# Chunked weight loading, coarser TensorE waits, and a peeled, re-banked pipeline for the last two graphs

A Trainium2 kernel in raw Bass, reviewed for correctness before it was run.

## The reference

~~~python
import numpy as np
import jax
import jax.numpy as jnp
def _softmax(x, axis=-1):
    return jax.nn.softmax(x, axis=axis)
def _gelu(x):
    return jax.nn.gelu(x, approximate=True)
def _silu(x):
    return jax.nn.silu(x)
def _sigmoid(x):
    return jax.nn.sigmoid(x)
def _layernorm(x, axis=-1, eps=1e-5):
    m = jnp.mean(x, axis=axis, keepdims=True)
    v = jnp.var(x, axis=axis, keepdims=True)
    return (x - m) / jnp.sqrt(v + eps)
def _scatter_add(tgt, idx, src, axis=0):
    return tgt.at[idx].add(src)
def _segment_sum(src, seg, n):
    return jax.ops.segment_sum(src, seg, n)
kernel_name = 'mk_adj_seq_d1_adj_512_ac7c18'
def setup_inputs(seed: int = 0):
    np.random.seed(seed)
    _w = jnp.asarray
    def _rec_inputs():
        import jax
        import jax.numpy as jnp
        _gk = jax.random.key(seed)
        x = 7.22e-05 + 1 * jax.random.normal(jax.random.fold_in(_gk, 1), (32, 512, 512), jnp.float32)
        _w = (1.0 + jnp.arange(512, dtype=jnp.float32)) ** -0.5
        _w = _w / _w.mean()
        _pij = jnp.clip(0.0078125 * _w[:, None] * _w[None, :], 0.0, 1.0)
        _a = jax.random.uniform(jax.random.fold_in(_gk, 2), (32, 512, 512)) < _pij
        adj = _a.astype(jnp.int32)
        return x, adj
    x, adj = _rec_inputs()
    def _L0_gnn_setup():
        import jax, jax.numpy as jnp
        import numpy as np
        import math
        D = 512
        B, L = (8, 2048)
        EPS = 1e-05
        def layer_norm(y, gamma, beta):
            mu = jnp.mean(y, axis=-1, keepdims=True)
            var = jnp.mean(jnp.square(y - mu), axis=-1, keepdims=True)
            return (y - mu) * jax.lax.rsqrt(var + EPS) * gamma + beta
        key = jax.random.key(seed)
        ks = jax.random.split(key, 8)
        s = 1.0 / math.sqrt(D)
        x = jax.random.normal(ks[0], (B, L, D), dtype=jnp.float32)
        adj = jax.random.randint(ks[1], (B, L, L), 0, 2, dtype=jnp.int32)
        Wq = jax.random.normal(ks[2], (D, D), dtype=jnp.float32) * s
        Wk = jax.random.normal(ks[3], (D, D), dtype=jnp.float32) * s
        Wv = jax.random.normal(ks[4], (D, D), dtype=jnp.float32) * s
        Wo = jax.random.normal(ks[5], (D, D), dtype=jnp.float32) * s
        bo = jnp.zeros((D,), dtype=jnp.float32)
        gamma = jnp.ones((D,), dtype=jnp.float32)
        beta = jnp.zeros((D,), dtype=jnp.float32)
        return {'x': x, 'adj': adj, 'Wq': Wq, 'Wk': Wk, 'Wv': Wv, 'Wo': Wo, 'bo': bo, 'gamma': gamma, 'beta': beta}
    _L0_gnn_all = _L0_gnn_setup()
    _L0_gnn_in = {k: v for k, v in _L0_gnn_all.items() if k in ('Wq', 'Wk', 'Wv', 'Wo', 'bo', 'gamma', 'beta', )}
    del _L0_gnn_all
    return {
        "x": x,
        "adj": adj,
        "L0_gnn_Wq": _L0_gnn_in["Wq"],
        "L0_gnn_Wk": _L0_gnn_in["Wk"],
        "L0_gnn_Wv": _L0_gnn_in["Wv"],
        "L0_gnn_Wo": _L0_gnn_in["Wo"],
        "L0_gnn_bo": _L0_gnn_in["bo"],
        "L0_gnn_gamma": _L0_gnn_in["gamma"],
        "L0_gnn_beta": _L0_gnn_in["beta"],
    }
def reference(x, adj, L0_gnn_Wq, L0_gnn_Wk, L0_gnn_Wv, L0_gnn_Wo, L0_gnn_bo, L0_gnn_gamma, L0_gnn_beta):
    import jax
    import jax.numpy as jnp
    def _L0_gnn_ref(x, adj, Wq, Wk, Wv, Wo, bo, gamma, beta):
        import jax, jax.numpy as jnp
        import numpy as np
        import math
        D = 512
        B, L = (8, 2048)
        EPS = 1e-05
        def layer_norm(y, gamma, beta):
            mu = jnp.mean(y, axis=-1, keepdims=True)
            var = jnp.mean(jnp.square(y - mu), axis=-1, keepdims=True)
            return (y - mu) * jax.lax.rsqrt(var + EPS) * gamma + beta
        d_out = Wq.shape[1]
        scale = 1.0 / math.sqrt(d_out)
        Q = x @ Wq
        K = x @ Wk
        V = x @ Wv
        sc = jnp.einsum('bld,bmd->blm', Q, K) * scale
        mask = adj == 0
        sc = jnp.where(mask, -jnp.inf, sc)
        all_inf = jnp.all(mask, axis=-1, keepdims=True)
        sc = jnp.where(all_inf, 0.0, sc)
        w = jax.nn.softmax(sc, axis=-1)
        out = jnp.einsum('blm,bmd->bld', w, V)
        y = x + out @ Wo + bo
        return layer_norm(y, gamma, beta)
    x = _L0_gnn_ref(x, adj, L0_gnn_Wq, L0_gnn_Wk, L0_gnn_Wv, L0_gnn_Wo, L0_gnn_bo, L0_gnn_gamma, L0_gnn_beta)
    return x
_drawn_inputs = setup_inputs
def setup_inputs(seed=0):
    import zlib
    import numpy as np
    out = dict(_drawn_inputs(seed))
    spreads = {'L0_gnn_bo': (0.0, 0.1), 'L0_gnn_gamma': (1.0, 0.2), 'L0_gnn_beta': (0.0, 0.1)}
    factors = {}
    for name, (base, spread) in spreads.items():
        noise = np.random.default_rng([zlib.crc32(name.encode()), seed]).standard_normal(out[name].shape)
        drawn = base * np.exp(spread * noise) if base else spread * noise
        out[name] = jnp.asarray(drawn.astype(out[name].dtype))
    for name, factor in factors.items():
        out[name] = (out[name] * factor).astype(out[name].dtype)
    return out
~~~

## The kernel before

This version passed the check below.

~~~python
from contextlib import ExitStack
import concourse.bass as bass
from concourse import mybir
F32 = mybir.dt.float32
F32R = mybir.dt.float32r
I32 = mybir.dt.int32
ALU = mybir.AluOpType
ACT = mybir.ActivationFunctionType
P = 128
EPS = 1e-5
MASKED = -(2.0 ** 126)
def graph_attention(nc, xT, x, adj, wqT, wkT, wvT, wo, bo, gamma, beta, out):
    B, L, D = x.shape
    C = D // P
    R = L // P
    assert L == D and C == R and B % 2 == 0
    SCALE = float(D) ** -0.5
    STEPS = R
    x_rows = x.rearrange("b (i p) d -> b p i d", p=P)
    adj_rows = adj.rearrange("b (i p) m -> b p i m", p=P)
    out_rows = out.rearrange("b (i p) d -> b p i d", p=P)
    with ExitStack() as ctx:
        def sb(name, shape, dt=F32):
            return ctx.enter_context(nc.sbuf_tensor(name, shape, dt))
        def sem(name):
            return ctx.enter_context(nc.semaphore(name))
        def split_pair(name):
            return sb(name + "_hi", [P, C, D], F32R), sb(name + "_lo", [P, C, D], F32R)
        m_qk = split_pair("m_qk")
        m_vo = split_pair("m_vo")
        x_t = [split_pair(f"x_t{k}") for k in range(2)]
        q_t = split_pair("q_t")
        v = [split_pair(f"v{k}") for k in range(2)]
        p_t = split_pair("p_t")
        x_t_raw = sb("x_t_raw", [P, C, L])
        adj_raw = sb("adj_raw", [P, R, L], I32)
        mask_add = sb("mask_add", [P, R, L])
        probs = sb("probs", [P, R, L])
        resid = [sb(f"resid{k}", [P, R, D]) for k in range(2)]
        y = [sb(f"y{k}", [P, R, D]) for k in range(2)]
        gamma_bc = sb("gamma_bc", [P, D])
        beta_bc = sb("beta_bc", [P, D])
        bo_bc = sb("bo_bc", [P, D])
        ident = sb("ident", [P, P])
        neg_max = sb("neg_max", [P, 2, R])
        row_sum = sb("row_sum", [P, 2, R])
        row_inv = sb("row_inv", [P, 2, R])
        stats = sb("stats", [P, 2, R, 6])
        mean_var = sb("mean_var", [P, 2, R, 2])
        var_eps = sb("var_eps", [P, 2, R])
        rstd = sb("rstd", [P, 2, R])
        neg_mean_rstd = sb("neg_mean_rstd", [P, 2, R])
        neg_mean = sb("neg_mean", [P, 2, R])
        minus_half = sb("minus_half", [P, R])
        minus_one = sb("minus_one", [P, R])
        eps = sb("eps", [P, R])
        wait_slot = sb("wait_slot", [P, 2, R, 2])
        banks = [ctx.enter_context(nc.psum_tensor(f"bank{k}", [P, 512], F32)) for k in range(8)]
        w_loaded = [sem(f"w_loaded{k}") for k in range(4)]
        ln_loaded = sem("ln_loaded")
        xt_loaded = sem("xt_loaded")
        adj_loaded = sem("adj_loaded")
        x_loaded = sem("x_loaded")
        w_hi = sem("w_hi")
        w_lo = sem("w_lo")
        m_ps = sem("m_ps")
        m_hi = sem("m_hi")
        m_lo = sem("m_lo")
        xt_hi = sem("xt_hi")
        xt_lo = sem("xt_lo")
        q_ps = sem("q_ps")
        q_hi = sem("q_hi")
        q_lo = sem("q_lo")
        v_ps = sem("v_ps")
        v_hi = sem("v_hi")
        v_lo = sem("v_lo")
        s_ps = sem("s_ps")
        mask_ready = sem("mask_ready")
        masked = sem("masked")
        exp_done = sem("exp_done")
        pt_ps = sem("pt_ps")
        pt_hi = sem("pt_hi")
        pt_lo = sem("pt_lo")
        o_ps = sem("o_ps")
        inv_ready = sem("inv_ready")
        resid_ready = sem("resid_ready")
        y_ready = sem("y_ready")
        stats_ready = sem("stats_ready")
        moments_ready = sem("moments_ready")
        rstd_step = sem("rstd_step")
        z_ready = sem("z_ready")
        scaled = sem("scaled")
        out_ready = sem("out_ready")
        stored = sem("stored")
        ident_zero = sem("ident_zero")
        ident_ready = sem("ident_ready")
        const_ready = sem("const_ready")
        w_raw = [resid[0], resid[1], y[0], y[1]]
        w_src = [wqT, wkT, wvT, wo]
        w_part = [v[0], v[1], p_t, q_t]
        def half_of(group):
            return banks[4 * (group % 2):4 * (group % 2) + 4]
        block = ctx.enter_context(nc.Block())
        @block.sync
        def _(sp):
            def load_xt(b):
                sp.dma_start(x_t_raw[:], xT[b]).then_inc(xt_loaded, 16)
            def load_adj(b):
                sp.dma_start(adj_raw[:], adj_rows[b]).then_inc(adj_loaded, 16)
            def load_x(b, par):
                sp.dma_start(resid[par][:], x_rows[b]).then_inc(x_loaded, 16)
            def store(b, par, first=False):
                if not first:
                    sp.wait_ge(stored, 16 * b)
                sp.wait_ge(out_ready, STEPS * b + STEPS)
                sp.dma_start(out_rows[b], y[par][:]).then_inc(stored, 16)
            def graph(b, par, ahead=2, behind=True, second=False):
                if ahead >= 1:
                    sp.wait_ge(mask_ready, b + 1)
                    load_adj(b + 1)
                    sp.wait_ge(resid_ready, STEPS * b + STEPS)
                    if behind:
                        sp.wait_ge(y_ready, STEPS * b)
                    load_x(b + 1, 1 - par)
                if ahead >= 2:
                    sp.wait_ge(xt_lo, STEPS * b + 2 * STEPS)
                    load_xt(b + 2)
                if behind:
                    store(b - 1, 1 - par, first=second)
            for k in range(4):
                sp.dma_start(w_raw[k][:], w_src[k].rearrange("(c p) n -> p c n", p=P)).then_inc(w_loaded[k], 16)
                if k == 1:
                    load_xt(0)
            for row, tile in ((gamma, gamma_bc), (beta, beta_bc), (bo, bo_bc)):
                sp.dma_start(tile[:], row.rearrange("(a d) -> a d", a=1).broadcast_to([P, D])).then_inc(ln_loaded, 16)
            load_adj(0)
            sp.wait_ge(xt_lo, STEPS)
            load_xt(1)
            sp.wait_ge(w_lo, 4)
            load_x(0, 0)
            graph(0, 0, behind=False)
            graph(1, 1, second=True)
            with sp.Fori(2, B - 4, 2) as b:
                graph(b, 0)
                graph(b + 1, 1)
            graph(B - 4, 0)
            graph(B - 3, 1)
            graph(B - 2, 0, ahead=1)
            graph(B - 1, 1, ahead=0)
            store(B - 1, 1)
            sp.wait_ge(stored, 16 * B)
        @block.tensor
        def _(pe):
            def product(bank, a, a_cols, b, signal):
                (a_hi, a_lo), (b_hi, b_lo) = a, b
                for c in range(C):
                    pe.matmul(bank[:], a_hi[:, c, a_cols], b_hi[:, c, :], start=(c == 0), stop=False)
                    pe.matmul(bank[:], a_hi[:, c, a_cols], b_lo[:, c, :], start=False, stop=False)
                    last = pe.matmul(bank[:], a_lo[:, c, a_cols], b_hi[:, c, :], start=False, stop=(c == C - 1))
                last.then_inc(signal, 1)
            def cols(k):
                return slice(P * k, P * k + P)
            def scores(b, par, first):
                pe.wait_ge(q_lo, STEPS * b + STEPS)
                if not first:
                    pe.wait_ge(v_lo, STEPS * b + STEPS)
                for i in range(R):
                    product(half_of(par)[i], q_t, cols(i), x_t[par], s_ps)
            def queries(b, par, first=False):
                pe.wait_ge(xt_lo, STEPS * b + STEPS)
                if first:
                    pe.wait_ge(v_lo, STEPS)
                else:
                    pe.wait_ge(y_ready, STEPS * b - STEPS)
                for e in range(C):
                    product(half_of(par)[e], m_qk, cols(e), x_t[par], q_ps)
            def transposes(b, par):
                for i in range(R):
                    pe.wait_ge(exp_done, STEPS * b + i + 1)
                    for j in range(R):
                        last = pe.transpose(half_of(par)[i][:, cols(j)], probs[:, i, cols(j)], ident[:])
                    last.then_inc(pt_ps, 1)
            def values(b, par, half):
                for m in range(R):
                    if half == par:
                        pe.wait_ge(q_lo, STEPS * b + m + 1)
                    product(half_of(half)[m], x_t[par], cols(m), m_vo, v_ps)
            def attend(b, par):
                p_hi, p_lo = p_t
                v_hi_part, v_lo_part = v[par]
                for i in range(R):
                    pe.wait_ge(pt_lo, STEPS * b + i + 1)
                    bank = half_of(par)[i]
                    for j in range(R):
                        at = slice(P * j, P * j + P)
                        pe.matmul(bank[:], p_hi[:, i, at], v_hi_part[:, j, :], start=(j == 0), stop=False)
                        pe.matmul(bank[:], p_hi[:, i, at], v_lo_part[:, j, :], start=False, stop=False)
                        last = pe.matmul(bank[:], p_lo[:, i, at], v_hi_part[:, j, :], start=False, stop=(j == R - 1))
                    last.then_inc(o_ps, 1)
            pe.wait_ge(w_lo, 2)
            for d in range(C):
                product(half_of(0)[d], w_part[0], cols(d), w_part[1], m_ps)
            pe.wait_ge(w_lo, 4)
            for d in range(C):
                product(half_of(1)[d], w_part[2], cols(d), w_part[3], m_ps)
            pe.wait_ge(m_lo, C)
            pe.wait_ge(xt_lo, STEPS)
            for e in range(C):
                product(half_of(0)[e], m_qk, cols(e), x_t[0], q_ps)
            pe.wait_ge(m_lo, 2 * C)
            values(0, 0, 1)
            def graph(b, par, first=False, last=False):
                scores(b, par, first)
                if not last:
                    queries(b + 1, 1 - par, first=first)
                if first:
                    pe.wait_ge(ident_ready, 1)
                transposes(b, par)
                if not last:
                    values(b + 1, 1 - par, 1 - par)
                attend(b, par)
            graph(0, 0, first=True)
            with pe.Fori(1, B - 1, 2) as b:
                graph(b, 1)
                graph(b + 1, 0)
            graph(B - 1, 1, last=True)
        @block.scalar
        def _(act):
            def high(dst, src, signal):
                act.activation(dst, src, ACT.Copy).then_inc(signal, 1)
            def split_xt(b, par):
                act.wait_ge(xt_loaded, 16 * b + 16)
                for c in range(C):
                    high(x_t[par][0][:, c, :], x_t_raw[:, c, :], xt_hi)
            def exponentials(b, par, first=False):
                if not first:
                    act.wait_ge(pt_ps, STEPS * b)
                for i in range(R):
                    act.wait_ge(masked, STEPS * b + i + 1)
                    act.activation(probs[:, i, :], half_of(par)[i][:], ACT.Exp, bias=neg_max[:, par, i:i + 1],
                                   scale=-1.0, accum_out=row_sum[:, par, i:i + 1]).then_inc(exp_done, 1)
            def normalise(b, par):
                act.wait_ge(rstd_step, 4 * b + 4)
                for i in range(R):
                    act.activation(y[par][:, i, :], y[par][:, i, :], ACT.Identity,
                                   bias=neg_mean_rstd[:, par, i:i + 1], scale=rstd[:, par, i:i + 1]).then_inc(z_ready, 1)
            def high_q(b, par):
                for e in range(C):
                    act.wait_ge(q_ps, STEPS * b + e + 1)
                    high(q_t[0][:, e, :], half_of(par)[e][:], q_hi)
            def high_v(b, par, half):
                for m in range(R):
                    act.wait_ge(v_ps, STEPS * b + m + 1)
                    high(v[par][0][:, m, :], half_of(half)[m][:], v_hi)
            def high_pt(b, par):
                for i in range(R):
                    act.wait_ge(pt_ps, STEPS * b + i + 1)
                    high(p_t[0][:, i, :], half_of(par)[i][:], pt_hi)
            for k in range(2):
                act.wait_ge(w_loaded[k], 16)
                high(w_part[k][0][:], w_raw[k][:], w_hi)
            split_xt(0, 0)
            for k in range(2, 4):
                act.wait_ge(w_loaded[k], 16)
                high(w_part[k][0][:], w_raw[k][:], w_hi)
            for k, m in enumerate((m_qk, m_vo)):
                for d in range(C):
                    act.wait_ge(m_ps, C * k + d + 1)
                    high(m[0][:, d, :], half_of(k)[d][:], m_hi)
            high_q(0, 0)
            high_v(0, 0, 1)
            split_xt(1, 1)
            def graph(b, par, ahead=2, behind=True):
                exponentials(b, par, first=not behind)
                if behind:
                    normalise(b - 1, 1 - par)
                if ahead >= 1:
                    high_q(b + 1, 1 - par)
                if ahead >= 2:
                    act.wait_ge(s_ps, STEPS * b + STEPS)
                    split_xt(b + 2, par)
                high_pt(b, par)
                if ahead >= 1:
                    high_v(b + 1, 1 - par, 1 - par)
            graph(0, 0, behind=False)
            with act.Fori(1, B - 3, 2) as b:
                graph(b, 1)
                graph(b + 1, 0)
            graph(B - 3, 1)
            graph(B - 2, 0, ahead=1)
            graph(B - 1, 1, ahead=0)
            normalise(B - 1, 1)
        @block.vector
        def _(dve):
            def low(dst, src, high_part, signal):
                dve.tensor_tensor(dst, src, high_part.bitcast(F32), ALU.subtract).then_inc(signal, 1)
            def split_xt(b, par):
                for c in range(C):
                    dve.wait_ge(xt_hi, STEPS * b + c + 1)
                    low(x_t[par][1][:, c, :], x_t_raw[:, c, :], x_t[par][0][:, c, :], xt_lo)
            def additive_mask(b):
                dve.wait_ge(adj_loaded, 16 * b + 16)
                dve.tensor_scalar(mask_add[:], adj_raw[:], 0.0, MASKED, ALU.is_equal, ALU.mult).then_inc(mask_ready, 1)
            def hold_wait(par, i, use):
                dve.memset(wait_slot[:, par, i, use:use + 1], 0.0)
            def mask_scores(b, par, i):
                if i == 0:
                    dve.wait_ge(mask_ready, b + 1)
                dve.wait_ge(s_ps, STEPS * b + i + 1)
                hold_wait(par, i, 0)
                bank = half_of(par)[i]
                dve.tensor_tensor_reduce(bank[:], bank[:], mask_add[:, i, :], -SCALE, 3.0e38, ALU.add, ALU.min,
                                         neg_max[:, par, i:i + 1]).then_inc(masked, 1)
            def moments(b, par, i):
                dve.wait_ge(y_ready, STEPS * b + i + 1)
                dve.bn_stats(stats[:, par, i, :], y[par][:, i, :]).then_inc(stats_ready, 1)
                dve.wait_ge(stats_ready, STEPS * b + i + 1)
                hold_wait(par, i, 1)
                dve.bn_aggr(mean_var[:, par, i, :], stats[:, par, i, :]).then_inc(moments_ready, 1)
            def low_q(b, par):
                for e in range(C):
                    dve.wait_ge(q_hi, STEPS * b + e + 1)
                    low(q_t[1][:, e, :], half_of(par)[e][:], q_t[0][:, e, :], q_lo)
            def low_v(b, par, half):
                for m in range(R):
                    dve.wait_ge(v_hi, STEPS * b + m + 1)
                    low(v[par][1][:, m, :], half_of(half)[m][:], v[par][0][:, m, :], v_lo)
            def low_pt(b, par):
                for i in range(R):
                    dve.wait_ge(pt_hi, STEPS * b + i + 1)
                    low(p_t[1][:, i, :], half_of(par)[i][:], p_t[0][:, i, :], pt_lo)
            def outputs(b, par, reuse):
                dve.wait_ge(exp_done, STEPS * b + STEPS)
                dve.reciprocal(row_inv[:, par, :], row_sum[:, par, :]).then_inc(inv_ready, 1)
                dve.wait_ge(inv_ready, b + 1)
                dve.wait_ge(resid_ready, STEPS * b + STEPS)
                if reuse:
                    dve.wait_ge(stored, 16 * b - 16)
                for i in range(R):
                    dve.wait_ge(o_ps, STEPS * b + i + 1)
                    dve.scalar_tensor_tensor(y[par][:, i, :], half_of(par)[i][:], row_inv[:, par, i:i + 1],
                                             resid[par][:, i, :], ALU.mult, ALU.add).then_inc(y_ready, 1)
            for k in range(2):
                dve.wait_ge(w_hi, k + 1)
                low(w_part[k][1][:], w_raw[k][:], w_part[k][0][:], w_lo)
            split_xt(0, 0)
            for k in range(2, 4):
                dve.wait_ge(w_hi, k + 1)
                low(w_part[k][1][:], w_raw[k][:], w_part[k][0][:], w_lo)
            for k, m in enumerate((m_qk, m_vo)):
                for d in range(C):
                    dve.wait_ge(m_hi, C * k + d + 1)
                    low(m[1][:, d, :], half_of(k)[d][:], m[0][:, d, :], m_lo)
            additive_mask(0)
            low_q(0, 0)
            low_v(0, 0, 1)
            split_xt(1, 1)
            def graph(b, par, ahead=2, behind=True, reuse=True):
                for i in range(R):
                    mask_scores(b, par, i)
                    if behind:
                        moments(b - 1, 1 - par, i)
                if ahead >= 1:
                    low_q(b + 1, 1 - par)
                    additive_mask(b + 1)
                if ahead >= 2:
                    split_xt(b + 2, par)
                low_pt(b, par)
                if ahead >= 1:
                    low_v(b + 1, 1 - par, 1 - par)
                outputs(b, par, reuse)
            graph(0, 0, behind=False, reuse=False)
            graph(1, 1, reuse=False)
            with dve.Fori(2, B - 2, 2) as b:
                graph(b, 0)
                graph(b + 1, 1)
            graph(B - 2, 0, ahead=1)
            graph(B - 1, 1, ahead=0)
            for i in range(R):
                moments(B - 1, 1, i)
        @block.gpsimd
        def _(pool):
            pool.memset(minus_half[:], -0.5).then_inc(const_ready, 1)
            pool.memset(minus_one[:], -1.0).then_inc(const_ready, 1)
            pool.memset(eps[:], EPS).then_inc(const_ready, 1)
            pool.memset(ident[:], 0.0).then_inc(ident_zero, 1)
            pool.wait_ge(ident_zero, 1)
            pool.affine_select(out=ident[:], in_=ident[:], compare_op=ALU.not_equal, fill=1.0, base=0,
                               pattern=[[-1, P]], channel_multiplier=1).then_inc(ident_ready, 1)
            pool.wait_ge(const_ready, 3)
            pool.wait_ge(ln_loaded, 48)
            def residual(b, par):
                pool.wait_ge(x_loaded, 16 * b + 16)
                for i in range(R):
                    pool.tensor_tensor(resid[par][:, i, :], resid[par][:, i, :], bo_bc[:], ALU.add).then_inc(resid_ready, 1)
            def deviation(b, par):
                pool.wait_ge(moments_ready, STEPS * b + STEPS)
                pool.tensor_tensor(var_eps[:, par, :], mean_var[:, par, :, 1], eps[:], ALU.add).then_inc(rstd_step, 1)
                pool.wait_ge(rstd_step, 4 * b + 1)
                pool.tensor_tensor(rstd[:, par, :], var_eps[:, par, :], minus_half[:], ALU.pow).then_inc(rstd_step, 1)
                pool.tensor_tensor(neg_mean[:, par, :], mean_var[:, par, :, 0], minus_one[:], ALU.mult).then_inc(rstd_step, 1)
                pool.wait_ge(rstd_step, 4 * b + 3)
                pool.tensor_tensor(neg_mean_rstd[:, par, :], neg_mean[:, par, :], rstd[:, par, :], ALU.mult).then_inc(rstd_step, 1)
            def affine(b, par):
                for i in range(R):
                    pool.wait_ge(z_ready, STEPS * b + i + 1)
                    pool.tensor_tensor(y[par][:, i, :], y[par][:, i, :], gamma_bc[:], ALU.mult).then_inc(scaled, 1)
                for i in range(R):
                    pool.wait_ge(scaled, STEPS * b + i + 1)
                    pool.tensor_tensor(y[par][:, i, :], y[par][:, i, :], beta_bc[:], ALU.add).then_inc(out_ready, 1)
            residual(0, 0)
            with pool.Fori(0, B - 2, 2) as b:
                residual(b + 1, 1)
                deviation(b, 0)
                affine(b, 0)
                residual(b + 2, 0)
                deviation(b + 1, 1)
                affine(b + 1, 1)
            residual(B - 1, 1)
            deviation(B - 2, 0)
            affine(B - 2, 0)
            deviation(B - 1, 1)
            affine(B - 1, 1)
def kernel(x, adj, L0_gnn_Wq, L0_gnn_Wk, L0_gnn_Wv, L0_gnn_Wo, L0_gnn_bo, L0_gnn_gamma, L0_gnn_beta):
    import numpy as np
    import concourse.bacc as bacc
    from concourse.bass_utils import run_bass_kernel_spmd
    x = np.asarray(x)
    B, L, D = x.shape
    arrays = {
        "xT": np.ascontiguousarray(x.transpose(0, 2, 1).reshape(B, D // P, P, L).transpose(0, 2, 1, 3)),
        "x": np.ascontiguousarray(x),
        "adj": np.ascontiguousarray(np.asarray(adj)),
        "wqT": np.ascontiguousarray(np.asarray(L0_gnn_Wq).T),
        "wkT": np.ascontiguousarray(np.asarray(L0_gnn_Wk).T),
        "wvT": np.ascontiguousarray(np.asarray(L0_gnn_Wv).T),
        "wo": np.ascontiguousarray(np.asarray(L0_gnn_Wo)),
        "bo": np.ascontiguousarray(np.asarray(L0_gnn_bo)),
        "gamma": np.ascontiguousarray(np.asarray(L0_gnn_gamma)),
        "beta": np.ascontiguousarray(np.asarray(L0_gnn_beta)),
    }
    nc = bacc.Bacc("TRN2", target_bir_lowering=False, num_devices=1)
    args = [nc.dram_tensor(f"in_{n}", a.shape, mybir.dt.from_np(a.dtype), kind="ExternalInput").ap() for n, a in arrays.items()]
    out = nc.dram_tensor("out_y", x.shape, F32, kind="ExternalOutput").ap()
    graph_attention(nc, *args, out)
    r = run_bass_kernel_spmd(nc, [{f"in_{n}": a for n, a in arrays.items()}], core_ids=[0])
    return r.results[0]["out_y"]
~~~

## The change

The change shortens the start and the tail of the attention pipeline. Weights arrive in 128-row chunks, so the two weight products can begin on the first chunk, and steady-state TensorE waits are merged into fewer, coarser ones. The last two graphs are peeled so that attention and scores swap PSUM halves and overlap. The final layer norm runs chunk by chunk on VectorE and GpSimd, with one store per chunk.

~~~diff
--- before.py
+++ after.py
@@ -55,9 +55,9 @@
         minus_one = sb("minus_one", [P, R])
         eps = sb("eps", [P, R])
         wait_slot = sb("wait_slot", [P, 2, R, 2])
         banks = [ctx.enter_context(nc.psum_tensor(f"bank{k}", [P, 512], F32)) for k in range(8)]
-        w_loaded = [sem(f"w_loaded{k}") for k in range(4)]
+        w_loaded = [sem(f"w_loaded{k}") for k in range(2 * C)]
         ln_loaded = sem("ln_loaded")
         xt_loaded = sem("xt_loaded")
         adj_loaded = sem("adj_loaded")
         x_loaded = sem("x_loaded")
@@ -87,8 +87,13 @@
         y_ready = sem("y_ready")
         stats_ready = sem("stats_ready")
         moments_ready = sem("moments_ready")
         rstd_step = sem("rstd_step")
+        last_var = sem("last_var")
+        last_rstd = sem("last_rstd")
+        last_scaled = sem("last_scaled")
+        last_out = sem("last_out")
+        last_stored = sem("last_stored")
         z_ready = sem("z_ready")
         scaled = sem("scaled")
         out_ready = sem("out_ready")
         stored = sem("stored")
@@ -126,18 +131,19 @@
                     sp.wait_ge(xt_lo, STEPS * b + 2 * STEPS)
                     load_xt(b + 2)
                 if behind:
                     store(b - 1, 1 - par, first=second)
-            for k in range(4):
-                sp.dma_start(w_raw[k][:], w_src[k].rearrange("(c p) n -> p c n", p=P)).then_inc(w_loaded[k], 16)
-                if k == 1:
-                    load_xt(0)
+            for k in range(2 * C):
+                for w in (2 * (k // C), 2 * (k // C) + 1):
+                    c = k % C
+                    sp.dma_start(w_raw[w][:, c, :], w_src[w][P * c:P * c + P, :]).then_inc(w_loaded[k], 16)
+            load_xt(0)
             for row, tile in ((gamma, gamma_bc), (beta, beta_bc), (bo, bo_bc)):
                 sp.dma_start(tile[:], row.rearrange("(a d) -> a d", a=1).broadcast_to([P, D])).then_inc(ln_loaded, 16)
             load_adj(0)
             sp.wait_ge(xt_lo, STEPS)
             load_xt(1)
-            sp.wait_ge(w_lo, 4)
+            sp.wait_ge(w_lo, 4 * C)
             load_x(0, 0)
             graph(0, 0, behind=False)
             graph(1, 1, second=True)
             with sp.Fori(2, B - 4, 2) as b:
@@ -146,10 +152,13 @@
             graph(B - 4, 0)
             graph(B - 3, 1)
             graph(B - 2, 0, ahead=1)
             graph(B - 1, 1, ahead=0)
-            store(B - 1, 1)
-            sp.wait_ge(stored, 16 * B)
+            for i in range(R):
+                sp.wait_ge(last_out, i + 1)
+                sp.dma_start(out_rows[B - 1][:, i, :], y[1][:, i, :]).then_inc(last_stored, 16)
+            sp.wait_ge(stored, 16 * (B - 1))
+            sp.wait_ge(last_stored, 16 * R)
         @block.tensor
         def _(pe):
             def product(bank, a, a_cols, b, signal):
                 (a_hi, a_lo), (b_hi, b_lo) = a, b
@@ -159,86 +168,106 @@
                     last = pe.matmul(bank[:], a_lo[:, c, a_cols], b_hi[:, c, :], start=False, stop=(c == C - 1))
                 last.then_inc(signal, 1)
             def cols(k):
                 return slice(P * k, P * k + P)
-            def scores(b, par, first):
+            def scores(b, par, half, first=False, last=False):
                 pe.wait_ge(q_lo, STEPS * b + STEPS)
-                if not first:
+                if last:
+                    pe.wait_ge(pt_lo, STEPS * b)
+                elif not first:
                     pe.wait_ge(v_lo, STEPS * b + STEPS)
                 for i in range(R):
-                    product(half_of(par)[i], q_t, cols(i), x_t[par], s_ps)
+                    product(half_of(half)[i], q_t, cols(i), x_t[par], s_ps)
             def queries(b, par, first=False):
                 pe.wait_ge(xt_lo, STEPS * b + STEPS)
                 if first:
                     pe.wait_ge(v_lo, STEPS)
                 else:
                     pe.wait_ge(y_ready, STEPS * b - STEPS)
                 for e in range(C):
                     product(half_of(par)[e], m_qk, cols(e), x_t[par], q_ps)
-            def transposes(b, par):
-                for i in range(R):
-                    pe.wait_ge(exp_done, STEPS * b + i + 1)
+            def transposes(b, half, last=False):
+                if not last:
+                    pe.wait_ge(exp_done, STEPS * b + STEPS)
+                for i in range(R):
+                    if last:
+                        pe.wait_ge(exp_done, STEPS * b + i + 1)
                     for j in range(R):
-                        last = pe.transpose(half_of(par)[i][:, cols(j)], probs[:, i, cols(j)], ident[:])
-                    last.then_inc(pt_ps, 1)
-            def values(b, par, half):
+                        done = pe.transpose(half_of(half)[i][:, cols(j)], probs[:, i, cols(j)], ident[:])
+                    done.then_inc(pt_ps, 1)
+            def values(b, par, half, free=None):
+                if free is not None:
+                    pe.wait_ge(*free)
                 for m in range(R):
-                    if half == par:
-                        pe.wait_ge(q_lo, STEPS * b + m + 1)
+                    if free is None and m % 2 == 0:
+                        pe.wait_ge(q_lo, STEPS * b + m + 2)
                     product(half_of(half)[m], x_t[par], cols(m), m_vo, v_ps)
-            def attend(b, par):
+            def attend(b, par, half, by_chunk=False):
                 p_hi, p_lo = p_t
                 v_hi_part, v_lo_part = v[par]
-                for i in range(R):
-                    pe.wait_ge(pt_lo, STEPS * b + i + 1)
-                    bank = half_of(par)[i]
+                if not by_chunk:
+                    pe.wait_ge(pt_lo, STEPS * b + STEPS)
+                for i in range(R):
+                    if by_chunk:
+                        pe.wait_ge(pt_lo, STEPS * b + i + 1)
+                    bank = half_of(half)[i]
                     for j in range(R):
-                        at = slice(P * j, P * j + P)
-                        pe.matmul(bank[:], p_hi[:, i, at], v_hi_part[:, j, :], start=(j == 0), stop=False)
-                        pe.matmul(bank[:], p_hi[:, i, at], v_lo_part[:, j, :], start=False, stop=False)
-                        last = pe.matmul(bank[:], p_lo[:, i, at], v_hi_part[:, j, :], start=False, stop=(j == R - 1))
-                    last.then_inc(o_ps, 1)
-            pe.wait_ge(w_lo, 2)
-            for d in range(C):
-                product(half_of(0)[d], w_part[0], cols(d), w_part[1], m_ps)
-            pe.wait_ge(w_lo, 4)
-            for d in range(C):
-                product(half_of(1)[d], w_part[2], cols(d), w_part[3], m_ps)
+                        pe.matmul(bank[:], p_hi[:, i, cols(j)], v_hi_part[:, j, :], start=(j == 0), stop=False)
+                        pe.matmul(bank[:], p_hi[:, i, cols(j)], v_lo_part[:, j, :], start=False, stop=False)
+                        done = pe.matmul(bank[:], p_lo[:, i, cols(j)], v_hi_part[:, j, :], start=False, stop=(j == R - 1))
+                    done.then_inc(o_ps, 1)
+            for k in range(2):
+                (a_hi, a_lo), (b_hi, b_lo) = w_part[2 * k], w_part[2 * k + 1]
+                for c in range(C):
+                    pe.wait_ge(w_lo, 2 * (C * k + c + 1))
+                    for d in range(C):
+                        bank = half_of(k)[d]
+                        pe.matmul(bank[:], a_hi[:, c, cols(d)], b_hi[:, c, :], start=(c == 0), stop=False)
+                        pe.matmul(bank[:], a_hi[:, c, cols(d)], b_lo[:, c, :], start=False, stop=False)
+                        done = pe.matmul(bank[:], a_lo[:, c, cols(d)], b_hi[:, c, :], start=False, stop=(c == C - 1))
+                        if c == C - 1:
+                            done.then_inc(m_ps, 1)
             pe.wait_ge(m_lo, C)
             pe.wait_ge(xt_lo, STEPS)
             for e in range(C):
                 product(half_of(0)[e], m_qk, cols(e), x_t[0], q_ps)
-            pe.wait_ge(m_lo, 2 * C)
-            values(0, 0, 1)
-            def graph(b, par, first=False, last=False):
-                scores(b, par, first)
-                if not last:
-                    queries(b + 1, 1 - par, first=first)
-                if first:
-                    pe.wait_ge(ident_ready, 1)
+            values(0, 0, 1, free=(m_lo, 2 * C))
+            pe.wait_ge(ident_ready, 1)
+            def graph(b, par, first=False):
+                scores(b, par, par, first=first)
+                queries(b + 1, 1 - par, first=first)
                 transposes(b, par)
-                if not last:
-                    values(b + 1, 1 - par, 1 - par)
-                attend(b, par)
+                values(b + 1, 1 - par, 1 - par)
+                attend(b, par, par)
             graph(0, 0, first=True)
-            with pe.Fori(1, B - 1, 2) as b:
+            with pe.Fori(1, B - 2, 2) as b:
                 graph(b, 1)
                 graph(b + 1, 0)
-            graph(B - 1, 1, last=True)
+            graph(B - 3, 1)
+            scores(B - 2, 0, 0)
+            queries(B - 1, 1)
+            transposes(B - 2, 0)
+            pe.wait_ge(q_lo, STEPS * B)
+            attend(B - 2, 0, 1, by_chunk=True)
+            scores(B - 1, 1, 0, last=True)
+            values(B - 1, 1, 1, free=(y_ready, STEPS * (B - 1)))
+            transposes(B - 1, 0, last=True)
+            pe.wait_ge(v_lo, STEPS * B)
+            attend(B - 1, 1, 1, by_chunk=True)
         @block.scalar
         def _(act):
             def high(dst, src, signal):
                 act.activation(dst, src, ACT.Copy).then_inc(signal, 1)
             def split_xt(b, par):
                 act.wait_ge(xt_loaded, 16 * b + 16)
                 for c in range(C):
                     high(x_t[par][0][:, c, :], x_t_raw[:, c, :], xt_hi)
-            def exponentials(b, par, first=False):
+            def exponentials(b, par, half, first=False):
                 if not first:
                     act.wait_ge(pt_ps, STEPS * b)
                 for i in range(R):
                     act.wait_ge(masked, STEPS * b + i + 1)
-                    act.activation(probs[:, i, :], half_of(par)[i][:], ACT.Exp, bias=neg_max[:, par, i:i + 1],
+                    act.activation(probs[:, i, :], half_of(half)[i][:], ACT.Exp, bias=neg_max[:, par, i:i + 1],
                                    scale=-1.0, accum_out=row_sum[:, par, i:i + 1]).then_inc(exp_done, 1)
             def normalise(b, par):
                 act.wait_ge(rstd_step, 4 * b + 4)
                 for i in range(R):
@@ -251,46 +280,47 @@
             def high_v(b, par, half):
                 for m in range(R):
                     act.wait_ge(v_ps, STEPS * b + m + 1)
                     high(v[par][0][:, m, :], half_of(half)[m][:], v_hi)
-            def high_pt(b, par):
+            def high_pt(b, half):
                 for i in range(R):
                     act.wait_ge(pt_ps, STEPS * b + i + 1)
-                    high(p_t[0][:, i, :], half_of(par)[i][:], pt_hi)
-            for k in range(2):
-                act.wait_ge(w_loaded[k], 16)
-                high(w_part[k][0][:], w_raw[k][:], w_hi)
+                    high(p_t[0][:, i, :], half_of(half)[i][:], pt_hi)
+            for k in range(2 * C):
+                act.wait_ge(w_loaded[k], 32)
+                for w in (2 * (k // C), 2 * (k // C) + 1):
+                    high(w_part[w][0][:, k % C, :], w_raw[w][:, k % C, :], w_hi)
+            for d in range(C):
+                act.wait_ge(m_ps, d + 1)
+                high(m_qk[0][:, d, :], half_of(0)[d][:], m_hi)
             split_xt(0, 0)
-            for k in range(2, 4):
-                act.wait_ge(w_loaded[k], 16)
-                high(w_part[k][0][:], w_raw[k][:], w_hi)
-            for k, m in enumerate((m_qk, m_vo)):
-                for d in range(C):
-                    act.wait_ge(m_ps, C * k + d + 1)
-                    high(m[0][:, d, :], half_of(k)[d][:], m_hi)
+            for d in range(C):
+                act.wait_ge(m_ps, C + d + 1)
+                high(m_vo[0][:, d, :], half_of(1)[d][:], m_hi)
             high_q(0, 0)
             high_v(0, 0, 1)
             split_xt(1, 1)
             def graph(b, par, ahead=2, behind=True):
-                exponentials(b, par, first=not behind)
+                exponentials(b, par, par, first=not behind)
                 if behind:
                     normalise(b - 1, 1 - par)
-                if ahead >= 1:
-                    high_q(b + 1, 1 - par)
+                high_q(b + 1, 1 - par)
                 if ahead >= 2:
                     act.wait_ge(s_ps, STEPS * b + STEPS)
                     split_xt(b + 2, par)
                 high_pt(b, par)
-                if ahead >= 1:
+                if ahead >= 2:
                     high_v(b + 1, 1 - par, 1 - par)
             graph(0, 0, behind=False)
             with act.Fori(1, B - 3, 2) as b:
                 graph(b, 1)
                 graph(b + 1, 0)
             graph(B - 3, 1)
             graph(B - 2, 0, ahead=1)
-            graph(B - 1, 1, ahead=0)
-            normalise(B - 1, 1)
+            exponentials(B - 1, 1, 0)
+            normalise(B - 2, 0)
+            high_v(B - 1, 1, 1)
+            high_pt(B - 1, 0)
         @block.vector
         def _(dve):
             def low(dst, src, high_part, signal):
                 dve.tensor_tensor(dst, src, high_part.bitcast(F32), ALU.subtract).then_inc(signal, 1)
@@ -302,14 +332,14 @@
                 dve.wait_ge(adj_loaded, 16 * b + 16)
                 dve.tensor_scalar(mask_add[:], adj_raw[:], 0.0, MASKED, ALU.is_equal, ALU.mult).then_inc(mask_ready, 1)
             def hold_wait(par, i, use):
                 dve.memset(wait_slot[:, par, i, use:use + 1], 0.0)
-            def mask_scores(b, par, i):
+            def mask_scores(b, par, i, half):
                 if i == 0:
                     dve.wait_ge(mask_ready, b + 1)
                 dve.wait_ge(s_ps, STEPS * b + i + 1)
                 hold_wait(par, i, 0)
-                bank = half_of(par)[i]
+                bank = half_of(half)[i]
                 dve.tensor_tensor_reduce(bank[:], bank[:], mask_add[:, i, :], -SCALE, 3.0e38, ALU.add, ALU.min,
                                          neg_max[:, par, i:i + 1]).then_inc(masked, 1)
             def moments(b, par, i):
                 dve.wait_ge(y_ready, STEPS * b + i + 1)
@@ -324,61 +354,76 @@
             def low_v(b, par, half):
                 for m in range(R):
                     dve.wait_ge(v_hi, STEPS * b + m + 1)
                     low(v[par][1][:, m, :], half_of(half)[m][:], v[par][0][:, m, :], v_lo)
-            def low_pt(b, par):
+            def low_pt(b, half):
                 for i in range(R):
                     dve.wait_ge(pt_hi, STEPS * b + i + 1)
-                    low(p_t[1][:, i, :], half_of(par)[i][:], p_t[0][:, i, :], pt_lo)
-            def outputs(b, par, reuse):
+                    low(p_t[1][:, i, :], half_of(half)[i][:], p_t[0][:, i, :], pt_lo)
+            def inverse_sums(b, par, reuse=True):
                 dve.wait_ge(exp_done, STEPS * b + STEPS)
                 dve.reciprocal(row_inv[:, par, :], row_sum[:, par, :]).then_inc(inv_ready, 1)
                 dve.wait_ge(inv_ready, b + 1)
                 dve.wait_ge(resid_ready, STEPS * b + STEPS)
                 if reuse:
                     dve.wait_ge(stored, 16 * b - 16)
-                for i in range(R):
-                    dve.wait_ge(o_ps, STEPS * b + i + 1)
-                    dve.scalar_tensor_tensor(y[par][:, i, :], half_of(par)[i][:], row_inv[:, par, i:i + 1],
-                                             resid[par][:, i, :], ALU.mult, ALU.add).then_inc(y_ready, 1)
-            for k in range(2):
-                dve.wait_ge(w_hi, k + 1)
-                low(w_part[k][1][:], w_raw[k][:], w_part[k][0][:], w_lo)
+            def output(b, par, i, half):
+                dve.wait_ge(o_ps, STEPS * b + i + 1)
+                dve.scalar_tensor_tensor(y[par][:, i, :], half_of(half)[i][:], row_inv[:, par, i:i + 1],
+                                         resid[par][:, i, :], ALU.mult, ALU.add).then_inc(y_ready, 1)
+            for k in range(2 * C):
+                for w in (2 * (k // C), 2 * (k // C) + 1):
+                    dve.wait_ge(w_hi, 2 * k + w % 2 + 1)
+                    low(w_part[w][1][:, k % C, :], w_raw[w][:, k % C, :], w_part[w][0][:, k % C, :], w_lo)
+            for d in range(C):
+                dve.wait_ge(m_hi, d + 1)
+                low(m_qk[1][:, d, :], half_of(0)[d][:], m_qk[0][:, d, :], m_lo)
             split_xt(0, 0)
-            for k in range(2, 4):
-                dve.wait_ge(w_hi, k + 1)
-                low(w_part[k][1][:], w_raw[k][:], w_part[k][0][:], w_lo)
-            for k, m in enumerate((m_qk, m_vo)):
-                for d in range(C):
-                    dve.wait_ge(m_hi, C * k + d + 1)
-                    low(m[1][:, d, :], half_of(k)[d][:], m[0][:, d, :], m_lo)
+            for d in range(C):
+                dve.wait_ge(m_hi, C + d + 1)
+                low(m_vo[1][:, d, :], half_of(1)[d][:], m_vo[0][:, d, :], m_lo)
             additive_mask(0)
             low_q(0, 0)
             low_v(0, 0, 1)
             split_xt(1, 1)
             def graph(b, par, ahead=2, behind=True, reuse=True):
                 for i in range(R):
-                    mask_scores(b, par, i)
+                    mask_scores(b, par, i, par)
                     if behind:
                         moments(b - 1, 1 - par, i)
-                if ahead >= 1:
-                    low_q(b + 1, 1 - par)
-                    additive_mask(b + 1)
+                low_q(b + 1, 1 - par)
+                additive_mask(b + 1)
                 if ahead >= 2:
                     split_xt(b + 2, par)
                 low_pt(b, par)
-                if ahead >= 1:
+                if ahead >= 2:
                     low_v(b + 1, 1 - par, 1 - par)
-                outputs(b, par, reuse)
+                inverse_sums(b, par, reuse)
+                for i in range(R):
+                    output(b, par, i, par if ahead >= 2 else 1 - par)
             graph(0, 0, behind=False, reuse=False)
             graph(1, 1, reuse=False)
             with dve.Fori(2, B - 2, 2) as b:
                 graph(b, 0)
                 graph(b + 1, 1)
             graph(B - 2, 0, ahead=1)
-            graph(B - 1, 1, ahead=0)
             for i in range(R):
+                mask_scores(B - 1, 1, i, 0)
+                moments(B - 2, 0, i)
+            low_v(B - 1, 1, 1)
+            inverse_sums(B - 1, 1)
+            low_pt(B - 1, 0)
+            for i in range(R):
+                chunk = y[1][:, i, :]
+                output(B - 1, 1, i, 1)
                 moments(B - 1, 1, i)
+                dve.wait_ge(moments_ready, STEPS * (B - 1) + i + 1)
+                dve.scalar_tensor_tensor(chunk, chunk, mean_var[:, 1, i, 0:1], gamma_bc[:],
+                                         ALU.subtract, ALU.mult).then_inc(last_scaled, 1)
+                dve.wait_ge(last_rstd, i + 1)
+                dve.wait_ge(last_scaled, i + 1)
+                dve.scalar_tensor_tensor(chunk, chunk, rstd[:, 1, i:i + 1], beta_bc[:],
+                                         ALU.mult, ALU.add).then_inc(last_out, 1)
         @block.gpsimd
         def _(pool):
             pool.memset(minus_half[:], -0.5).then_inc(const_ready, 1)
             pool.memset(minus_one[:], -1.0).then_inc(const_ready, 1)
@@ -418,10 +463,13 @@
                 affine(b + 1, 1)
             residual(B - 1, 1)
             deviation(B - 2, 0)
             affine(B - 2, 0)
-            deviation(B - 1, 1)
-            affine(B - 1, 1)
+            for i in range(R):
+                pool.wait_ge(moments_ready, STEPS * (B - 1) + i + 1)
+                pool.tensor_tensor(var_eps[:, 1, i:i + 1], mean_var[:, 1, i, 1:2], eps[:, 0:1], ALU.add).then_inc(last_var, 1)
+                pool.wait_ge(last_var, i + 1)
+                pool.tensor_tensor(rstd[:, 1, i:i + 1], var_eps[:, 1, i:i + 1], minus_half[:, 0:1], ALU.pow).then_inc(last_rstd, 1)
 def kernel(x, adj, L0_gnn_Wq, L0_gnn_Wk, L0_gnn_Wv, L0_gnn_Wo, L0_gnn_bo, L0_gnn_gamma, L0_gnn_beta):
     import numpy as np
     import concourse.bacc as bacc
     from concourse.bass_utils import run_bass_kernel_spmd
~~~

## The check

The check is the build for the chip, then a run in the instruction-level simulator with its race detector on. The run must end, and the outputs must be finite and agree with the reference within bounds. The ways it can end:

A. it passes
B. a data race: two accesses to the same memory (SBUF, PSUM or DRAM) that nothing orders, a PSUM bank conflict among them
C. a semaphore race: a wait that different increments can meet, or an increment or clear that is not ordered with a wait and can change what the wait sees
D. deadlock or hang: instructions wait on each other for ever, whether the build finds the cycle, the simulator stops, or the run times out
E. NaN or inf turns up in an output or on the way
F. wrong values: finite, but they differ from the reference by more than the check allows
G. a read of memory that was never written or still holds another tile's data, or an access out of bounds
H. the build refuses the kernel: no space, an operand or instruction that the hardware rules do not allow, or a check of the builder such as low-precision accumulation
I. the chip stops the program with an error

## The review, before the run

Constants: B=32, C=R=STEPS=4. Half 0 is banks 0-3 and half 1 is banks 4-7.

**Weight prologue: safe.**
- Each `w_loaded[k]` gets two DMAs of 16, and ACT waits for the full 32.
- `w_hi` is waited at `2 * k + w % 2 + 1`, which matches ACT's order. `w_lo` ends at 16.
- PE waits `2 * (C * k + c + 1)`, at most 16. SP waits `4 * C` before reusing `resid[0]`.
- The four interleaved accumulation groups sit in four separate banks, so no `start` clears another group.
- The slice `w_src[w][P * c:P * c + P, :]` equals the old `(c p) n` layout.

**Coarser steady-state waits: safe.** `exp_done`, `pt_lo` and the paired `q_lo` waits are only stronger than before. Their producers do not depend on the PE work being held.

**Peeled tail, taken alone: safe.**
- `attend(B - 2, 0, 1)` follows `q_lo >= 128`, so half 1 has been drained of the queries.
- `scores(B - 1, 1, 0, last=True)` follows `pt_lo >= 124`.
- `values(B - 1, 1, 1)` waits for `y_ready >= 124`, and the last `attend` waits for `v_lo >= 128`.
- DVE and ACT use the same halves.

**Final layer norm: safe.**
- DVE waits on its own `moments_ready` and `last_scaled`, and on GpSimd's `last_rstd`.
- `gamma_bc` and `beta_bc` are ordered through `ln_loaded`, then `resid_ready`.
- Reuse of `mean_var[:, 1]` is ordered through `stored >= 480`.
- `stored` totals 31·16 = 496 and `last_stored` totals 64; both match SP's final waits.

**Trip counts.**
- SP: `Fori(2, B - 4, 2)` covers 2..27, then 28..31 are peeled.
- ACT: `Fori(1, B - 3, 2)` takes b=1..27 and covers graphs 1..28, then 29, 30, 31.
- DVE: `Fori(2, B - 2, 2)` covers 2..29, then 30 and 31.
- GpSimd: covers 0..29, then 30 and 31.
- PE: `with pe.Fori(1, B - 2, 2) as b:` is range(1, 30, 2), so b=1, 3, ..., 29. Its last trip runs graph(29,1) and graph(30,0). The code then issues `graph(B - 3, 1)`, which is graph 29 again, followed by the peeled 30 and 31. PE does graphs 29 and 30 twice. The bound that fits the tail is `B - 3`.

**What the extra trip does.**
- In-loop graph(30,0) puts `values(31)` in half 1 and `attend(30)` in half 0, bringing `o_ps` to 124.
- DVE's graph(30, `ahead=1`) runs `output(b, par, i, par if ahead >= 2 else 1 - par)`. It therefore reads half 1, gated only on `o_ps` 121..124, and gets value products instead of attention.
- PE then enters the repeated graph 29. `scores(29, 1, 1)` waits for `q_lo >= 120` and `v_lo >= 120`, both long met (each counter is at least 124 by then). It writes banks 4-7.
- Nothing makes PE wait for `y_ready` 121..124, so PE's write of bank 4 and DVE's `scalar_tensor_tensor` read of bank 4 are unordered.
- The repeated scores also lift `s_ps` to 128, which releases `mask_scores(31)` on half 0. The repeated `queries(30, 0)` waits only for `xt_lo >= 124` and `y_ready >= 116`, so it overwrites half 0 with no order against that mask pass or against `exponentials(31)`.

The PSUM page of the Trainium skill says that two engines on one bank and quadrant need a guard; here there is none.

**Other outcomes.** No hang follows, because every PE wait in the repeated work is already met and the later counters only run high. With no race report, graphs 30 and 31 would still be wrong. A pass needs a loop that rounds its trip count down: 29/2 to 14 trips, ending at b=27. A builder that demands an even division would refuse the loop. An ordinary "less than end" loop gives 15 trips.

The place that deserves the least trust is the PE loop bound against the peeled graphs after it.

Chances: A 9%, B 69%, C 2%, D 5%, E 1%, F 8%, G 1%, H 4%, I 1%.

Forecast: B

## The result

The version failed with a data race.

~~~text
PsumBankConflict: PSUM bank conflict (core 0): PE WRITE(bank4) and the earlier DVE READ(bank4) both use PSUM bank 4, partitions 0-31, and nothing orders them: the earlier instruction is DVE instruction #1444 and engine PE is only synchronized with DVE instructions through #1442. Two engines may not access one 2048-byte PSUM bank within the same 32-partition quadrant at the same time, reads included and whether or not their bytes overlap (here partitions 0-127 on DVE and 0-127 on PE): the bank is one single-ported RAM per partition and the hardware does not arbitrate. On trn2 the NEFF runs to completion and NRT reports TRAINIUM_NC_ERROR_TYPE_PSUM_COLLISION (NRT_EXEC_COMPLETED_WITH_ERR, code 1004), a colliding read can return corrupted data and a colliding Activation or DVE write is mostly dropped; measured for every pairing of a PE write, an Activation read or write and a DVE read or write in one block, clean across quadrants and across banks. Order the two with a semaphore wait, or put them on different banks. (neuron-cc's scheduler fences such pairs, in a pass concourse does not run; Tile serializes the accesses to each PSUM bank.)
Prior Instruction I-2523 : DVE TensorScalarPtr wait:S[o_ps]>=121 out=[dt.float32@y0_set:[[2048, 128], [1, 512]]] in=[dt.float32@bank4_set:[[512, 128], [1, 512]], dt.float32@row_inv_set:[[8, 128], [1, 1]], dt.float32@resid0_set:[[2048, 128], [1, 512]]] op0=AluOpType.mult reverse0=False op1=AluOpType.add reverse1=False apply_transpose=False is_tensor_scalar_addr=False is_scalar_tensor_tensor=True is_tensor_tensor_scan=False negate_second_output=False  update:S[y_ready]++1
Current Instruction I-1094 :  PE Matmult wait:S[v_lo]>=120 out=[dt.float32@bank4_set:[[512, 128], [1, 512]]] in=[dt.float32r@x_t1_hi_set:[[2048, 128], [1, 512]], dt.float32r@q_t_hi_set:[[2048, 128], [1, 128]]] start_tensor_calc=True stop_tensor_calc=False tile_size=(128, 128) tile_position=(0, 0) 
~~~

## The repair

A later version passed the same check. Against the failing version:

~~~diff
--- before.py
+++ after.py
@@ -239,7 +239,7 @@
                 values(b + 1, 1 - par, 1 - par)
                 attend(b, par, par)
             graph(0, 0, first=True)
-            with pe.Fori(1, B - 2, 2) as b:
+            with pe.Fori(1, B - 3, 2) as b:
                 graph(b, 1)
                 graph(b + 1, 0)
             graph(B - 3, 1)
~~~

## Why

The fault is the loop bound on TensorE in front of its peeled graphs:

`with pe.Fori(1, B - 2, 2) as b:`, followed by `graph(B - 3, 1)` and the written-out work for B-2 and B-1.

**Trip count.** With B=32 the loop starts at 1, steps by 2 and stays below 30, so b = 1, 3, ..., 29. Each trip runs graphs b and b+1. The last trip therefore runs graphs 29 and 30, and the peeled code runs 29 and 30 again. The old bound `B - 1` stops below 31 and gives the same last trip. Peeling two more graphs out of the loop needed one trip fewer, and moving an end by 1 under step 2 removed none.

**Events behind the message.**
1. The last trip runs `graph(b + 1, 0)` as graph 30. Its `values(31, 1, 1)` fills half 1, and its `attend(30, 0, 0)` writes half 0. The first attended chunk raises `o_ps` to 4·30 + 1 = 121.
2. DVE is in `graph(B - 2, 0, ahead=1)`. There `output(b, par, i, par if ahead >= 2 else 1 - par)` picks half 1. With b=30 and i=0 it waits for `o_ps` at 121 and reads bank 4. This is the message's prior instruction: `wait:S[o_ps]>=121`, inputs `bank4`, `row_inv` and `resid0`, output `y0`.
3. PE goes on to the repeated `graph(B - 3, 1)`. `scores(29, 1, 1)` waits for `q_lo` and `v_lo` at 4·29 + 4 = 120, both met long before. Its first product writes bank 4. This is the message's current instruction: `wait:S[v_lo]>=120`, stationary `q_t_hi`, moving `x_t1_hi`.

An `o_ps` of 121 takes 30 whole attends and one chunk of a 31st. So the PE write that comes after that DVE read cannot belong to the first pass over graph 29. The reported matmul is the repeat.

No PE wait lies between the two accesses on anything DVE raises after the read. The semaphore that read raises is `y_ready`. The first later PE wait that would cover it is `values(B - 1, 1, 1, free=(y_ready, STEPS * (B - 1)))`, far down the peeled tail.

**The repair.** It changes one line, to `pe.Fori(1, B - 3, 2)`. The trips are b = 1..27, covering graphs 1..28, and 29, 30 and 31 run once in the peeled code. That is the bound the ScalarE loop already uses. The peeled `attend(B - 2, 0, 1, by_chunk=True)` now fills half 1 with what DVE's `output` expects. The next PE write to half 1 is `values(B - 1, 1, 1, ...)`, which waits for `y_ready` at 124, after all four reads.

This cures the cause, because the duplicated work is gone; no wait was added to quiet the check. The chunked weights, merged waits, exchanged halves and chunked layer norm stay as they were, and the later version passes with them, so none of them is the fault; the exchanged halves matter here because they are why DVE reads bank 4 for graph 30.

**Not settled.** The printed message reports one conflict. By the code, the repeated `queries(30, 0)` also writes half 0 with no order against `mask_scores` and `exponentials` of graph 31. Also by the code, DVE's output for graph 30 can be built from value products, giving wrong numbers even without an overlap in time. Both are not run.

## On a chip

Yes. The PSUM page of the Trainium skill says that a TensorE write and a VectorE read on the same bank and quadrant at the same time are not arbitrated: the run ends with error 1004 and the read can return wrong data. Whether the two overlap on a given run depends on timing, but by the code, even without an overlap, DVE can read graph 31's value products, or the repeated work written over them, from half 1 as attention for graph 30 (not run).

## The review in hindsight

The review named the fault, the line and the exact pair of accesses, and its forecast of B was right. The deciding step was listing the trips of each engine's loop with B=32 and setting them beside the graphs peeled after it: "range(1, 30, 2), so b=1, 3, ..., 29. Its last trip runs graph(29,1) and graph(30,0)."

It then followed the extra trip to the bank. DVE's `output` for graph 30 reads half 1, the repeated `scores(29, 1, 1)` writes banks 4-7, and the PE waits in between are on counters already past their targets. The message shows that read, at `o_ps` 121, and that write, at `v_lo` 120.

It also cleared the peeled tail "taken alone", the weight prologue and the final layer norm. The later version, which changes only the bound, bears this out by passing.

## What to carry to other kernels

When iterations are peeled out of a loop with step 2, write out the trips of every engine's loop with real numbers and check that loop plus peeled code covers each index exactly once. Lowering an end bound by less than the step may remove no trip at all. Repeated work on one engine can meet waits on ever-rising semaphores that are already satisfied; such waits do not hold it back, and it can write a PSUM bank that another engine is still reading.
